# A change to a kernel

A Trainium2 kernel in raw Bass. Each change is traced through the code before it is run; then its result is given, and at the end why.

## The inputs

The reference program's inputs, by name, type and shape:

~~~text
x: float32 [3125, 64]
src: int32 [100000]
dst: int32 [100000]
edge_weight: float32 [100000]
L1_gnn_W_self: float32 [64, 64]
L1_gnn_b_self: float32 [64]
L1_gnn_W_neigh: float32 [64, 64]
L1_gnn_b_neigh: float32 [64]
L2_gnn_Wxz: float32 [3, 64, 64]
L2_gnn_bxz: float32 [64]
L2_gnn_Whz: float32 [3, 64, 64]
L2_gnn_bhz: float32 [64]
L2_gnn_Wxr: float32 [3, 64, 64]
L2_gnn_bxr: float32 [64]
L2_gnn_Whr: float32 [3, 64, 64]
L2_gnn_bhr: float32 [64]
L2_gnn_Wxh: float32 [3, 64, 64]
L2_gnn_bxh: float32 [64]
L2_gnn_Whh: float32 [3, 64, 64]
L2_gnn_bhh: float32 [64]
L3_gnn_qTrans: float32 [64, 64]
L3_gnn_kTrans: float32 [64, 64]
L3_gnn_vTrans: float32 [64, 64]
~~~

## The kernel

This version passes the check below. Parts that the changes do not touch are left out, as marked.

~~~python
from contextlib import ExitStack
import concourse.bass as bass
from concourse import mybir
P = 128
N = 3125
D = 64
E = 100000
HEADS = 4
HD = D // HEADS
T = -(-N // P)
NR = T * P
LAST = N - (T - 1) * P
EC = -(-E // P)
G = 8
GE = G * P
NG = -(-EC // G)
ECP = NG * G
FULL = E // EC
REST = E - FULL * EC
CELLS = NR * NR
PAD_SRC = NR - 1
BANK = 512
CHUNKS = [(c, min(BANK, NR - c)) for c in range(0, NR, BANK)]
PAIRS = T // 2
NPROP = 6
SMALL = 26
EPS = 1e-5
CLIP = 10.0
VW = 32
NPART = 6
QPART = [0, 0, 0, 1, 1, 2]
KPART = [0, 1, 2, 0, 1, 0]
ALU = mybir.AluOpType
ACT = mybir.ActivationFunctionType
AX = mybir.AxisListType
# ... lines 36 to 39 left out
def gnn_layers(nc, x, src, dst, edge_weight, W_self, b_self, W_neigh, b_neigh,
               Wxz, bxz, bhz, Wxh, bxh, bhh, qTrans, kTrans, vTrans, out):
    with ExitStack() as ctx:
        def sb(name, shape, dt, c=ctx):
            return c.enter_context(nc.sbuf_tensor(name, shape, dt))
        table = nc.dram_tensor("table", [CELLS + GE, 2], F32, kind="Internal").ap()
        keys_dram = nc.dram_tensor("keys_dram", [NG, P * G], F32, kind="Internal").ap()
        weights_dram = nc.dram_tensor("weights_dram", [NR, NR], F32, kind="Internal").ap()
        counts_dram = nc.dram_tensor("counts_dram", [NR, NR], F32, kind="Internal").ap()
# ... lines 49 to 59 left out
            "qk": sb("qk", [D, 2 * D], F32),
# ... lines 61 to 71 left out
def build_table(nc, c, k, sb, table, keys_dram, x, src, dst, edge_weight, W_self, b_self, W_neigh, b_neigh,
                Wxz, bxz, bhz, Wxh, bxh, bhh, qTrans, kTrans, vTrans):
    def sem(name):
        return c.enter_context(nc.semaphore(name))
# ... lines 76 to 84 left out
    earlier = sb("earlier", [P, P], BF16, c)
# ... lines 86 to 98 left out
    totals = c.enter_context(nc.psum_tensor("totals", [P, 2, BANK], F32))
    turned = c.enter_context(nc.psum_tensor("turned", [P, BANK], F32))
# ... lines 101 to 107 left out
    parts_ready, parts_g_ready = sem("parts_ready"), sem("parts_g_ready")
# ... lines 109 to 116 left out
    with nc.Block() as block:
        @block.sync
        def _(sp):
            sp.wait_ge(edges_cleared, 3)
            edge_dmas(sp, src_i, src)
            edge_dmas(sp, dst_i, dst)
            edge_dmas(sp, w_e, edge_weight)
            sp.wait_ge(small_cleared, 2)
            small = [(k["x"][:, 0:T - 1, :], x[0:(T - 1) * P].rearrange("(t p) f -> p t f", p=P)),
                     (k["x"][0:LAST, T - 1, :], x[(T - 1) * P:N]),
                     (self_in[:], W_self), (neigh_in[:, 0], W_neigh), (neigh_in[:, 1], W_neigh),
                     (k["qk"][:, 0:D], qTrans), (k["qk"][:, D:2 * D], kTrans), (k["v"][:], vTrans)]
            for g, w in enumerate((Wxz, Wxh)):
                cols = slice(g * D, (g + 1) * D)
                small += [(k["cheb0"][0:D, cols], w[0]), (cheb2_in[:, cols], w[2])]
                for half in range(2):
                    rows = slice(half * D, (half + 1) * D)
                    small += [(k["cheb1"][rows, cols], w[1]), (k["cheb2"][rows, cols], w[2])]
            for to, frm in small:
                sp.dma_start(to, frm).then_inc(small_landed, 16)
            row = slice(D, D + 1)
            for to, frm in ((k["w_self"][row, :], b_self), (bias_in[row, 0:D], b_neigh),
                            (k["cheb0"][row, 0:D], bxz), (bias_in[row, D:2 * D], bhz),
                            (k["cheb0"][row, D:2 * D], bxh), (bias_in[row, 2 * D:3 * D], bhh)):
                sp.dma_start(to, frm.rearrange("(a f) -> a f", a=1)).then_inc(small_landed, 16)
            sp.wait_ge(keys_ready, 1)
            sp.dma_start(keys_dram.rearrange("g (p j) -> p g j", j=G),
                         keys[:].rearrange("p (g j) -> p g j", j=G)).then_inc(keys_stored, 16)
            sp.wait_ge(keys_stored, 16)
            def load_row(g, b):
                sp.dma_start(key_row[:, b, :], keys_dram[bass.ds(g, 1), :].to_broadcast([P, GE])
                             ).then_inc(row_landed[b], 16)
            for b in range(2):
                load_row(b, b)
            with sp.Fori(1, NG // 2) as i:
                for b in range(2):
                    sp.wait_ge(compared, 2 * i - 1 + b)
                    load_row(2 * i + b, b)
        @block.scalar
        def _(act):
            act.wait_ge(zeros_ready, 1)
            cells2 = table[0:CELLS].rearrange("(t p c) two -> t p (c two)", p=P, c=NR)
            with act.Fori(0, T) as t:
                act.dma_start(cells2[bass.ds(t, 1)].rearrange("a p c -> (a p) c"), zeros[:]).then_inc(table_zeroed, 16)
            act.dma_start(table[CELLS:CELLS + GE].rearrange("(p j) two -> p (j two)", p=P),
                          zeros[:, 0:2 * G]).then_inc(table_zeroed, 16)
            act.wait_ge(turned_ready, 1)
            nc.scalar.copy(k["w_neigh"][:], turned[:, 0:D]).then_inc(turned_copied, 1)
            nc.scalar.copy(k["w_self"][0:D, :], turned[0:D, D:2 * D]).then_inc(turned_copied, 1)
            act.wait_ge(parts_ready, 1)
            def take_parts(g, b):
                nc.scalar.copy(parts_g[:, b].rearrange("p j c -> p (j c)"),
                               parts[:].rearrange("p j c -> p (j c)")[:, bass.ds(g * (G * 10), G * 10)]
                               ).then_inc(parts_g_ready, 1)
            for b in range(2):
                take_parts(b, b)
            with act.Fori(1, NG // 2) as i:
                for b in range(2):
                    act.wait_ge(totals_ready, 2 * i - 1 + b)
                    take_parts(2 * i + b, b)
# ... lines 177 to 179 left out
            def link(ins):
                steps[0] += 1
                ins.then_inc(dve_step, 1)
                dve.wait_ge(dve_step, steps[0])
# ... lines 184 to 247 left out
        def _(pe):
            pe.wait_ge(small_landed, 16 * SMALL)
            pe.wait_ge(pool_step, 4)
            nc.tensor.transpose(turned[:, 0:D], neigh_in[:].rearrange("p a f -> p (a f)"), k["ident"][0:D, 0:D])
            nc.tensor.transpose(turned[0:D, D:2 * D], self_in[:], k["ident"][0:D, 0:D]).then_inc(turned_ready, 1)
            with pe.Fori(0, NG // 2) as i:
                for b in range(2):
                    g = 2 * i + b
                    pe.wait_ge(totals_free, g + 1)
                    pe.wait_ge(parts_g_ready, g + 1)
                    pe.wait_ge(equal_ready, g + 1)
                    by_column = equal[b][:, 0:G * GE].rearrange("p (j q m) -> p j m q", j=G, m=G)
                    for m in range(G):
                        sums = totals[:, b, 8 * m:8 * m + 5]
                        for j in range(G):
                            flagged = 0 if j < m else 5
                            nc.tensor.matmul(sums, by_column[:, j, m, :], parts_g[:, b, j, flagged:flagged + 5],
                                             start=(j == 0), stop=False, skip_group_check=True)
                        ins = nc.tensor.matmul(sums[:, 4:5], equal_earlier[:, b, m, :], ones_bf[:, 0:1],
                                               start=False, stop=True, skip_group_check=True)
                    ins.then_inc(totals_ready, 1)
        @block.gpsimd
        def _(pool):
            nc.gpsimd.iota(dummy[:], pattern=[[P, G]], base=CELLS, channel_multiplier=1,
                           allow_small_or_imprecise_dtypes=True).then_inc(pool_step, 1)
            nc.gpsimd.iota(valid[:], pattern=[[1, ECP]], base=0, channel_multiplier=EC,
                           allow_small_or_imprecise_dtypes=True).then_inc(pool_step, 1)
            pool.wait_ge(small_cleared, 2)
            nc.gpsimd.affine_select(out=earlier[:], in_=ones_bf[:], compare_op=ALU.is_gt, fill=0.0, base=0,
                                    pattern=[[1, P]], channel_multiplier=-1).then_inc(pool_step, 1)
            pool.wait_ge(dve_step, 1)
            nc.gpsimd.affine_select(out=k["ident"][:], in_=ones_f[:], compare_op=ALU.is_equal, fill=0.0, base=0,
                                    pattern=[[-1, P]], channel_multiplier=1).then_inc(pool_step, 1)
            pool.wait_ge(zeros_ready, 1)
            nc.gpsimd.affine_select(out=k["fold"][:], in_=zeros[:, 0:D], compare_op=ALU.not_equal, fill=1.0, base=0,
                                    pattern=[[-1, D]], channel_multiplier=1).then_inc(pool_step, 1)
            pool.wait_ge(pool_step, 5)
            nc.gpsimd.affine_select(out=k["fold"][:], in_=k["fold"][:], compare_op=ALU.not_equal, fill=1.0, base=-D,
                                    pattern=[[-1, D]], channel_multiplier=1).then_inc(pool_step, 1)
            pool.wait_ge(table_zeroed, 16 * (T + 1))
            def scatter(b):
                for j in range(G):
                    nc.gpsimd.indirect_dma_start(
                        out=table, out_offset=bass.IndirectOffsetOnAxis(ap=cell[:, b, j:j + 1], axis=0),
                        in_=amount[:, b, j, :], in_offset=None, compute_op=ALU.add).then_inc(scattered, 16)
            pool.wait_ge(cells_ready, 1)
            pool.sem_inc(group_taken, 1)
            scatter(0)
            pool.wait_ge(cells_ready, 2)
            pool.wait_ge(scattered, 16 * G)
            pool.sem_inc(group_taken, 1)
            scatter(1)
            with pool.Fori(1, NG // 2) as i:
                for b in range(2):
                    pool.wait_ge(cells_ready, 2 * i + b + 1)
                    pool.wait_ge(scattered, (2 * i + b) * (16 * G))
                    pool.sem_inc(group_taken, 1)
                    scatter(b)
            pool.wait_ge(scattered, 16 * G * NG)
def split_table(nc, c, k, sb, table, weights_dram, counts_dram):
    def sem(name):
        return c.enter_context(nc.semaphore(name))
# ... lines 310 to 314 left out
    sums = c.enter_context(nc.psum_tensor("deg_sums", [P, 7, BANK], F32))
    nodes = c.enter_context(nc.psum_tensor("deg_nodes", [P, BANK], F32))
# ... lines 317 to 321 left out
    with nc.Block() as block:
        @block.sync
        def _(sp):
            rows = table[0:CELLS].rearrange("(t p c) two -> t p (c two)", p=P, c=NR)
            def load(t, b):
                sp.dma_start(cells[:, b].rearrange("p c two -> p (c two)"),
                             rows[bass.ds(t, 1)].rearrange("a p c -> (a p) c")).then_inc(landed[b], 16)
            def store(t, b):
                sp.wait_ge(w_split, t + 1)
                sp.dma_start(weights_dram[bass.ds(t * P, P), :], w_tile[:, b]).then_inc(stored[b], 16)
                sp.wait_ge(c_split, t + 1)
                sp.dma_start(counts_dram[bass.ds(t * P, P), :], c_tile[:, b]).then_inc(stored[b], 16)
            load(0, 0)
            load(1, 1)
            with sp.Fori(0, PAIRS - 1) as i:
                for b in range(2):
                    store(2 * i + b, b)
                    load(2 * i + 2 + b, b)
            store(T - 3, 0)
            load(T - 1, 0)
            store(T - 2, 1)
            store(T - 1, 0)
            sp.wait_ge(stored[0], 32 * (PAIRS + 1))
            sp.wait_ge(stored[1], 32 * PAIRS)
        @block.scalar
        def _(act):
            def split(t, i, b, first):
                act.wait_ge(landed[b], 16 * i + 16)
                if not first:
                    act.wait_ge(stored[b], 32 * i)
                nc.scalar.activation(w_tile[:, b], cells[:, b, :, 0], ACT.Copy,
                                     accum_out=k["deg_out"][:, bass.ds(t, 1)]).then_inc(w_split, 1)
            split(0, 0, 0, True)
            split(1, 0, 1, True)
            with act.Fori(1, PAIRS) as i:
                for b in range(2):
                    split(2 * i + b, i, b, False)
            split(T - 1, PAIRS, 0, False)
            act.wait_ge(degrees_added, T)
            for n, (c0, w) in enumerate(CHUNKS):
                ins = nc.scalar.copy(deg_row[:, c0:c0 + w], sums[0:1, n, 0:w])
            ins.then_inc(row_copied, 1)
        @block.vector
        def _(dve):
            nc.vector.memset(ones[:], 1.0).then_inc(ones_set, 1)
            nc.vector.memset(zero_row[:], 0.0).then_inc(ones_set, 1)
            def split(t, i, b, first):
                dve.wait_ge(landed[b], 16 * i + 16)
                if not first:
                    dve.wait_ge(stored[b], 32 * i)
                    dve.wait_ge(degrees_added, t - 1)
                nc.vector.tensor_copy(c_tile[:, b], cells[:, b, :, 1]).then_inc(c_split, 1)
            split(0, 0, 0, True)
            split(1, 0, 1, True)
            with dve.Fori(1, PAIRS) as i:
                for b in range(2):
                    split(2 * i + b, i, b, False)
            split(T - 1, PAIRS, 0, False)
            dve.wait_ge(turned, 1)
            nc.vector.tensor_copy(k["deg_in"][:], nodes[:, 0:T]).then_inc(deg_ready, 1)
            dve.wait_ge(deg_ready, 1)
        @block.tensor
        def _(pe):
            pe.wait_ge(ones_set, 2)
            for n, (c0, w) in enumerate(CHUNKS):
                nc.tensor.matmul(sums[0:1, n, 0:w], zero_row[:, 0:1], zero_row[:, 0:w], start=True, stop=False,
                                 skip_group_check=True)
            def add_up(t, b):
                pe.wait_ge(c_split, t + 1)
                for n, (c0, w) in enumerate(CHUNKS):
                    ins = nc.tensor.matmul(sums[0:1, n, 0:w], ones[:], c_tile[:, b, c0:c0 + w], start=False,
                                           stop=True, skip_group_check=True)
                ins.then_inc(degrees_added, 1)
            with pe.Fori(0, PAIRS) as i:
                for b in range(2):
                    add_up(2 * i + b, b)
            add_up(T - 1, 0)
            pe.wait_ge(row_copied, 1)
            for t in range(T):
                ins = nc.tensor.matmul(nodes[:, t:t + 1], deg_row[:, t * P:(t + 1) * P], ones[0:1, :], start=True,
                                       stop=True, skip_group_check=True)
            ins.then_inc(turned, 1)
def layer_norm(nc, dve, link, x, h, centred, stat, var_ready, std_ready, layer):
    whole = [P, T, D]
    link(nc.vector.tensor_reduce(stat[:, 0], x[:], AX.X, ALU.add))
    link(nc.vector.tensor_scalar(stat[:, 0], stat[:, 0], 1.0 / D, None, ALU.mult))
    link(nc.vector.tensor_tensor(centred[:], x[:], stat[:, 0].unsqueeze(2).to_broadcast(whole), ALU.subtract))
    link(nc.vector.tensor_tensor(h[:], centred[:], centred[:], ALU.mult))
    link(nc.vector.tensor_reduce(stat[:, 1], h[:], AX.X, ALU.add))
    nc.vector.tensor_scalar(stat[:, 1], stat[:, 1], 1.0 / D, EPS, ALU.mult, ALU.add).then_inc(var_ready, 1)
    dve.wait_ge(std_ready, layer + 1)
    link(nc.vector.reciprocal(stat[:, 0], stat[:, 2]))
    link(nc.vector.tensor_tensor(centred[:], centred[:], stat[:, 0].unsqueeze(2).to_broadcast(whole), ALU.mult))
    link(nc.vector.tensor_scalar(h[:], centred[:], 0.0, None, ALU.max))
def propagating_layers(nc, c, k, sb, weights_dram, counts_dram):
    def sem(name):
        return c.enter_context(nc.semaphore(name))
    x = k["x"]
    h, xs, tmp = sb("h", [P, T, D], F32, c), sb("xs", [P, T, D], F32, c), sb("tmp", [P, T, D], F32, c)
    stat = sb("stat", [P, 3, T], F32, c)
    acc = sb("acc", [P, T, D], F32, c)
    gate = sb("gate", [P, T, 2 * D], F32, c)
    h_t = sb("h_t", [D + 1, NR], F32, c)
# ... lines 425 to 427 left out
    clipped, scale = sb("deg_clipped", [P, 2, T], F32, c), sb("scale", [P, 5, T], F32, c)
    DINV, DIS, NDIS, INV, ROOT = range(5)
    zero_row = sb("zero_row_c", [1, BANK], BF16, c)
    banks = c.enter_context(nc.psum_tensor("banks", [P, 8, BANK], F32))
# ... lines 432 to 437 left out
    var_ready, std_ready = sem("var_ready"), sem("std_ready")
    deg_ready, root_ready = sem("deg_clipped_ready"), sem("deg_root_ready")
    h_ready, xs_ready = sem("h_ready"), sem("xs_ready")
# ... lines 441 to 444 left out
    USES = (PAIRS // 2 + 1, PAIRS // 2)
    with nc.Block() as block:
        @block.sync
        def _(sp):
            for prop in range(NPROP):
                matrix = (counts_dram if prop < 3 else weights_dram).rearrange("(t p) d -> p t d", p=P)
                with sp.Fori(0, PAIRS // 2) as i:
                    for b in range(2):
                        sp.wait_ge(slot_free[b], USES[b] * prop + i + 1)
                        sp.dma_start(tiles[:, b], matrix[:, bass.ds(4 * i + 2 * b, 2), :]
                                     ).then_inc(tiles_landed[b], 16)
                sp.wait_ge(slot_free[0], USES[0] * prop + USES[0])
                sp.dma_start(tiles[:, 0, 0], matrix[:, T - 1, :]).then_inc(tiles_landed[0], 16)
        @block.scalar
        def _(act):
            def root(layer):
                act.wait_ge(var_ready, layer + 1)
                nc.scalar.activation(stat[:, 2], stat[:, 1], ACT.Sqrt).then_inc(std_ready, 1)
            def copy_banks(stage, to, rows):
                act.wait_ge(banks_filled, order[stage] + 1)
                for n, (c0, w) in enumerate(CHUNKS):
                    ins = nc.scalar.copy(to[rows, c0:c0 + w], banks[rows, n, 0:w])
                ins.then_inc(banks_read, 1)
            def feed(prop):
                act.wait_ge(xs_ready, prop + 1)
                with act.Fori(0, PAIRS // 2) as i:
                    for b in range(2):
                        act.wait_ge(slot_free[b], USES[b] * prop + i + 1)
                        nc.scalar.copy(xs_pair[:, b], xs[:, bass.ds(4 * i + 2 * b, 2), :]).then_inc(pair_ready[b], 1)
                act.wait_ge(slot_free[0], USES[0] * prop + USES[0])
                nc.scalar.copy(xs_pair[:, 0, 0], xs[:, T - 1, :]).then_inc(pair_ready[0], 1)
                copy_banks(f"sums{prop}", y_t[:, 1 if prop == 5 else 0], slice(0, P))
            act.wait_ge(deg_ready, 1)
            nc.scalar.activation(scale[:, DINV:DIS + 1], clipped[:], ACT.Sqrt).then_inc(root_ready, 1)
            root(0)
            for prop in range(3):
                feed(prop)
            root(1)
            copy_banks("turn1", h_t, slice(0, D))
            feed(3)
            root(2)
            copy_banks("turn2", h_t, slice(0, D))
            feed(4)
            feed(5)
            act.wait_ge(gate_ready, 1)
            nc.scalar.activation(tmp[:], gate[:, :, 0:D], ACT.Sigmoid, scale=-1.0).then_inc(gate_done, 1)
            nc.scalar.activation(h[:], gate[:, :, D:2 * D], ACT.Tanh).then_inc(gate_done, 1)
        @block.vector
        def _(dve):
            steps = [0]
            def link(ins):
                steps[0] += 1
                ins.then_inc(dve_step, 1)
                dve.wait_ge(dve_step, steps[0])
            def nodes_of(stage, width=D, bank=0):
                dve.wait_ge(banks_filled, order[stage] + 1)
                return flat[:, bank * BANK:bank * BANK + T * width].rearrange("p (t f) -> p t f", f=width)
            def per_node(n, width=D):
                return scale[:, n].unsqueeze(2).to_broadcast([P, T, width])
            nc.vector.memset(zero_row[:], 0.0).then_inc(consts_set, 1)
            nc.vector.memset(h_t[D:D + 1, :], 1.0).then_inc(consts_set, 1)
            link(nc.vector.tensor_scalar(scale[:, ROOT], k["deg_out"][:], 0.0, None, ALU.is_gt))
            link(nc.vector.tensor_tensor(clipped[:, 1], k["deg_out"][:], scale[:, ROOT], ALU.mult))
            link(nc.vector.tensor_scalar(scale[:, INV], scale[:, ROOT], -1.0, 1.0, ALU.mult, ALU.add))
            link(nc.vector.tensor_tensor(clipped[:, 1], clipped[:, 1], scale[:, INV], ALU.max))
            nc.vector.tensor_scalar(clipped[:, 0], k["deg_in"][:], 1.0, None, ALU.max).then_inc(deg_ready, 1)
            dve.wait_ge(deg_ready, 1)
            link(nc.vector.reciprocal(scale[:, INV], clipped[:, 0]))
            dve.wait_ge(root_ready, 1)
            link(nc.vector.reciprocal(scale[:, DINV:DIS + 1], scale[:, DINV:DIS + 1]))
            link(nc.vector.tensor_tensor(scale[:, DIS], scale[:, DIS], scale[:, ROOT], ALU.mult))
            link(nc.vector.tensor_scalar(scale[:, NDIS], scale[:, DIS], -1.0, None, ALU.mult))
            link(nc.vector.tensor_scalar(scale[:, ROOT], k["deg_in"][:], 0.0, None, ALU.is_gt))
            link(nc.vector.tensor_tensor(scale[:, DINV], scale[:, DINV], scale[:, ROOT], ALU.mult))
            layer_norm(nc, dve, link, x, h, tmp, stat, var_ready, std_ready, 0)
            nc.vector.tensor_tensor(xs[:], h[:], per_node(DINV), ALU.mult).then_inc(xs_ready, 1)
            for prop in range(3):
                y = nodes_of(f"nodes{prop}")
                nc.vector.tensor_tensor(tmp[:], y, per_node(DINV), ALU.mult).then_inc(banks_read, 1)
                dve.wait_ge(banks_read, order[f"nodes{prop}"] + 1)
                if prop < 2:
                    nc.vector.tensor_tensor(xs[:], tmp[:], per_node(DINV), ALU.mult).then_inc(xs_ready, 1)
                link(nc.vector.tensor_tensor(acc[:], acc[:] if prop else h[:], tmp[:], ALU.add))
            link(nc.vector.scalar_tensor_tensor(x[:], acc[:], 0.25, x[:], ALU.mult, ALU.add))
            layer_norm(nc, dve, link, x, h, tmp, stat, var_ready, std_ready, 1)
            nc.vector.tensor_copy(xs[:], h[:]).then_inc(xs_ready, 1)
            own = nodes_of("linear3", bank=0)
            near = nodes_of("linear3", bank=4)
            link(nc.vector.tensor_tensor(x[:], own, x[:], ALU.add))
            nc.vector.tensor_tensor(tmp[:], near, per_node(INV), ALU.mult).then_inc(banks_read, 1)
            dve.wait_ge(banks_read, order["linear3"] + 1)
            link(nc.vector.tensor_tensor(x[:], x[:], tmp[:], ALU.add))
            layer_norm(nc, dve, link, x, h, tmp, stat, var_ready, std_ready, 2)
            nc.vector.tensor_tensor(xs[:], h[:], per_node(DIS), ALU.mult).then_inc(xs_ready, 1)
            y = nodes_of("nodes4")
            nc.vector.tensor_tensor(tmp[:], y, per_node(DIS), ALU.mult).then_inc(banks_read, 1)
            dve.wait_ge(banks_read, order["nodes4"] + 1)
            nc.vector.tensor_tensor(xs[:], tmp[:], per_node(NDIS), ALU.mult).then_inc(xs_ready, 1)
            near = nodes_of("gate_neigh", 2 * D)
            nc.vector.tensor_tensor(gate[:], near, per_node(NDIS, 2 * D), ALU.mult).then_inc(banks_read, 1)
            own = nodes_of("gate_self", 2 * D)
            dve.wait_ge(banks_read, order["gate_neigh"] + 1)
            nc.vector.tensor_tensor(gate[:], gate[:], own, ALU.add).then_inc(gate_ready, 1)
            dve.wait_ge(gate_done, 2)
            link(nc.vector.tensor_tensor(acc[:], tmp[:], h[:], ALU.mult))
            link(nc.vector.tensor_tensor(x[:], x[:], acc[:], ALU.add))
        @block.tensor
        def _(pe):
            def begin(stage):
                if order[stage]:
                    pe.wait_ge(banks_read, order[stage])
            def product(prop, turn=None):
# ... lines 557 to 578 left out
                nc.tensor.matmul(banks[0:1, 7, 0:1], zero_row[:, 0:1], zero_row[:, 0:1], start=True, stop=True,
                                 skip_group_check=True).then_inc(banks_filled, 1)
            def by_nodes(stage, terms, width, bank=0, last=True):
                for t in range(T):
                    to = flat[:, bank * BANK + t * width:bank * BANK + (t + 1) * width]
# ... lines 584 to 615 left out
def attention_layer(nc, c, k, sb, counts_dram, out):
    def sem(name):
        return c.enter_context(nc.semaphore(name))
    x = k["x"]
    h, tmp = sb("h_d", [P, T, D], F32, c), sb("tmp_d", [P, T, D], F32, c)
    stat = sb("stat_d", [P, 3, T], F32, c)
    h_t = sb("h_t_d", [D, NR], F32, c)
    qk_t = sb("qk_t", [P, NR], F32, c)
    part = sb("qk_part", [P, 3, NR], BF16, c)
    q6, k6 = sb("q6", [NPART * HD, HEADS, NR], BF16, c), sb("k6", [NPART * HD, HEADS, NR], BF16, c)
    v_all = sb("v_all", [P, T, HEADS, VW], F32, c)
    v_tile = sb("v_tile", [P, 2, HEADS * VW], F32, c)
    count = sb("count", [P, 2, 4, P], F32, c)
    e_att = sb("e_att", [P, HEADS, BANK], F32, c)
    p_att = sb("p_att", [P, 2, HEADS, BANK], F32, c)
    o_t = sb("o_t", [P, NR], F32, c)
    den = sb("den", [P, T, HEADS], F32, c)
    zero_row = sb("zero_row_d", [1, BANK], BF16, c)
    banks = c.enter_context(nc.psum_tensor("banks_d", [P, 8, BANK], F32))
    flat = banks[:].rearrange("p a b -> p (a b)")
    scores, count_t, acc = banks[:, 0:4], banks[:, 4:6], banks[:, 6]
    LO, HI = 4.5399929762484854e-05, 22026.465794806718
    dve_step, consts_set = sem("dve_step_d"), sem("consts_set_d")
    var_ready, std_ready = sem("var_ready_d"), sem("std_ready_d")
    h_ready, turned, h_t_ready = sem("h_ready_d"), sem("turned_d"), sem("h_t_ready")
    qk_ready, qk_copied, parts_ready = sem("qk_ready"), sem("qk_copied"), sem("qk_parts_ready")
    v_made, v_copied, rows_placed = sem("v_made"), sem("v_copied"), sem("rows_placed")
    count_landed = [sem(f"count_landed{b}") for b in range(2)]
    count_turned = [sem(f"count_turned{b}") for b in range(2)]
    v_ready = [sem(f"v_ready{b}") for b in range(2)]
    slot_used = [sem(f"slot_used{b}") for b in range(2)]
    v_taken = sem("v_taken")
    scored, expd = [sem(f"scored{f}") for f in range(2)], [sem(f"expd{f}") for f in range(2)]
    clipped, weighted = sem("clipped"), [sem(f"weighted{f}") for f in range(2)]
    acc_read = sem("acc_read")
    nodes_ready, out_ready, out_stored = sem("nodes_ready_d"), sem("out_ready"), sem("out_stored")
    SC = T // 4
    PLACED = 16 * 2 * NPART * HEADS
    def over_tiles(eng, c_reg, body):
        base, n0, n1 = c_reg * T, c_reg * (PAIRS + 1), c_reg * PAIRS
        with eng.Fori(0, PAIRS) as i:
            body(2 * i, 0, n0 + i, base + 2 * i)
            body(2 * i + 1, 1, n1 + i, base + 2 * i + 1)
        body(T - 1, 0, n0 + PAIRS, base + T - 1)
    def over_chunks(eng, chunk):
        with eng.Fori(0, SC) as ci:
            chunk(ci, 4)
        chunk(SC, T - 4 * SC)
    with nc.Block() as block:
        @block.sync
        def _(sp):
            sp.wait_ge(parts_ready, 1)
            for hd in range(HEADS):
                for n in range(NPART):
                    rows = slice(n * HD, (n + 1) * HD)
                    sp.dma_start(q6[rows, hd, :], part[hd * HD:(hd + 1) * HD, QPART[n], :]).then_inc(rows_placed, 16)
                    sp.dma_start(k6[rows, hd, :], part[D + hd * HD:D + (hd + 1) * HD, KPART[n], :]
                                 ).then_inc(rows_placed, 16)
            blocks = counts_dram.rearrange("(s p) d -> p s d", p=P)
            def chunk(ci, width):
                def load(t, b, n, u):
                    sp.wait_ge(count_turned[b], n + 1)
                    sp.dma_start(count[:, b, 0:width], blocks[:, bass.ds(4 * ci, width), bass.ds(t * P, P)]
                                 ).then_inc(count_landed[b], 16)
                over_tiles(sp, ci, load)
            over_chunks(sp, chunk)
            sp.wait_ge(out_ready, 1)
            sp.dma_start(out[0:(T - 1) * P].rearrange("(t p) f -> p t f", p=P), tmp[:, 0:T - 1]).then_inc(out_stored, 16)
            sp.dma_start(out[(T - 1) * P:N], tmp[0:LAST, T - 1]).then_inc(out_stored, 16)
            sp.wait_ge(out_stored, 32)
        @block.scalar
        def _(act):
            act.wait_ge(var_ready, 1)
            nc.scalar.activation(stat[:, 2], stat[:, 1], ACT.Sqrt).then_inc(std_ready, 1)
            act.wait_ge(turned, 1)
            for n, (c0, w) in enumerate(CHUNKS):
                ins = nc.scalar.copy(h_t[:, c0:c0 + w], banks[0:D, n, 0:w])
            ins.then_inc(h_t_ready, 1)
            act.wait_ge(qk_ready, 1)
            for n, (c0, w) in enumerate(CHUNKS):
                ins = nc.scalar.copy(qk_t[:, c0:c0 + w], banks[:, n, 0:w])
            ins.then_inc(qk_copied, 1)
            act.sem_inc(acc_read, 1)
            for f in range(2):
                act.sem_inc(expd[f], 1)
            def chunk(ci, width):
                def exps(t, b, n, u):
                    for f in range(2):
                        two = slice(2 * f, 2 * f + 2)
                        act.wait_ge(scored[f], u + 1)
                        act.wait_ge(weighted[f], u + 1)
                        nc.scalar.activation(e_att[:, two, 0:width * P], scores[:, two, 0:width * P], ACT.Exp
                                             ).then_inc(expd[f], 1)
                over_tiles(act, ci, exps)
                act.wait_ge(slot_used[0], (ci + 1) * (PAIRS + 1) + 1)
                nc.scalar.copy(o_t[:, bass.ds(ci * BANK, width * P)], acc[:, 0:width * P]).then_inc(acc_read, 1)
            over_chunks(act, chunk)
        @block.vector
        def _(dve):
            steps = [0]
            def link(ins):
                steps[0] += 1
                ins.then_inc(dve_step, 1)
                dve.wait_ge(dve_step, steps[0])
            nc.vector.memset(zero_row[:], 0.0).then_inc(consts_set, 1)
            link(nc.vector.memset(v_all[:], 0.0))
            link(nc.vector.memset(v_all[:, :, :, HD:HD + 1], 1.0))
            layer_norm(nc, dve, link, x, h, tmp, stat, var_ready, std_ready, 0)
            dve.sem_inc(h_ready, 1)
            dve.wait_ge(qk_copied, 1)
            link(nc.vector.tensor_copy(part[:, 0], qk_t[:]))
            link(nc.vector.tensor_tensor(qk_t[:], qk_t[:], part[:, 0], ALU.subtract))
            link(nc.vector.tensor_copy(part[:, 1], qk_t[:]))
            link(nc.vector.tensor_tensor(qk_t[:], qk_t[:], part[:, 1], ALU.subtract))
            nc.vector.tensor_copy(part[:, 2], qk_t[:]).then_inc(parts_ready, 1)
            dve.wait_ge(v_made, 1)
            nc.vector.tensor_copy(v_all[:, :, :, 0:HD],
                                  flat[:, 0:T * D].rearrange("p (t h f) -> p t h f", t=T, h=HEADS)).then_inc(v_copied, 1)
            for f in range(2):
                dve.sem_inc(weighted[f], 1)
            def chunk(ci, width):
                def weigh(t, b, n, u):
                    for f in range(2):
                        two = slice(2 * f, 2 * f + 2)
                        e = e_att[:, two, 0:width * P]
                        dve.wait_ge(expd[f], u + 2)
                        nc.vector.tensor_scalar(e, e, HI, LO, ALU.min, ALU.max).then_inc(clipped, 1)
                        if f == 0:
                            dve.wait_ge(count_turned[b], n + 2)
                            dve.wait_ge(slot_used[b], n + 1)
                        dve.wait_ge(clipped, 2 * u + f + 1)
                        nc.vector.tensor_tensor(p_att[:, b, two, 0:width * P], e,
                                                count_t[:, b, 0:width * P].unsqueeze(1).to_broadcast([P, 2, width * P]),
                                                ALU.mult).then_inc(weighted[f], 1)
                over_tiles(dve, ci, weigh)
            over_chunks(dve, chunk)
            dve.wait_ge(nodes_ready, 1)
            o = flat[:, 0:T * P].rearrange("p (t h f) -> p t h f", t=T, h=HEADS)
            link(nc.vector.tensor_scalar(den[:], o[:, :, :, HD], 1e-8, None, ALU.add))
            link(nc.vector.reciprocal(den[:], den[:]))
            link(nc.vector.tensor_tensor(tmp[:].rearrange("p t (h f) -> p (t h) f", h=HEADS),
                                         o[:, :, :, 0:HD].rearrange("p t h f -> p (t h) f"),
                                         den[:].rearrange("p t h -> p (t h)").unsqueeze(2).to_broadcast([P, T * HEADS, HD]),
                                         ALU.mult))
            nc.vector.tensor_tensor(tmp[:], tmp[:], x[:], ALU.add).then_inc(out_ready, 1)
        @block.gpsimd
        def _(pool):
            pool.wait_ge(v_copied, 1)
            def chunk(ci, width):
                def take(t, b, n, u):
                    pool.wait_ge(slot_used[b], n + 1)
                    pool.sem_inc(v_taken, 1)
                    nc.gpsimd.tensor_copy(v_tile[:, b], v_all[:, bass.ds(t, 1)].rearrange("p t h f -> p (t h f)")
                                          ).then_inc(v_ready[b], 1)
                over_tiles(pool, ci, take)
            over_chunks(pool, chunk)
        @block.tensor
        def _(pe):
            pe.wait_ge(h_ready, 1)
            for t in range(T):
                ins = nc.tensor.transpose(flat[0:D, t * P:(t + 1) * P], h[:, t, :], k["ident"][:])
            ins.then_inc(turned, 1)
            pe.wait_ge(h_t_ready, 1)
            for n, (c0, w) in enumerate(CHUNKS):
                ins = nc.tensor.matmul(banks[:, n, 0:w], k["qk"][:], h_t[:, c0:c0 + w], start=True, stop=True)
            ins.then_inc(qk_ready, 1)
            pe.wait_ge(qk_copied, 1)
            for t in range(T):
                ins = nc.tensor.matmul(flat[:, t * D:(t + 1) * D], h_t[:, t * P:(t + 1) * P], k["v"][:], start=True,
                                       stop=True, skip_group_check=True)
            ins.then_inc(v_made, 1)
            pe.wait_ge(v_copied, 1)
            pe.wait_ge(consts_set, 1)
            pe.wait_ge(rows_placed, PLACED)
            for b in range(2):
                pe.sem_inc(count_turned[b], 1)
                pe.sem_inc(slot_used[b], 1)
            def chunk(ci, width):
                W = width * P
                u0, n0, n1 = ci * T, ci * (PAIRS + 1), ci * PAIRS
                def score(t, b, n, u, slot_just_used=False):
                    for hd in range(HEADS):
                        f = hd // 2
                        if hd % 2 == 0:
                            pe.wait_ge(expd[f], u + 1)
                        ins = nc.tensor.matmul(scores[:, hd, 0:W], k6[:, hd, bass.ds(t * P, P)],
                                               q6[:, hd, bass.ds(ci * BANK, W)], start=True, stop=True)
                        if hd % 2:
                            ins.then_inc(scored[f], 1)
                    pe.wait_ge(count_landed[b], 16 * n + 16)
                    if slot_just_used:
                        pe.wait_ge(weighted[1], u + 1)
                    for s in range(width):
                        ins = nc.tensor.transpose(count_t[:, b, s * P:(s + 1) * P], count[:, b, s, :], k["ident"][:])
                    ins.then_inc(count_turned[b], 1)
                def add_values(b, n, u):
                    pe.wait_ge(v_ready[b], n + 1)
                    for f in range(2):
                        pe.wait_ge(weighted[f], u + 2)
                    for hd in range(HEADS):
                        ins = nc.tensor.matmul(acc[hd * VW:(hd + 1) * VW, 0:W], v_tile[:, b, hd * VW:(hd + 1) * VW],
                                               p_att[:, b, hd, 0:W], start=False, stop=True, skip_group_check=True)
                    ins.then_inc(slot_used[b], 1)
                pe.wait_ge(acc_read, ci + 1)
                nc.tensor.matmul(acc[:, 0:W], zero_row[:, 0:P], zero_row[:, 0:W], start=True, stop=False,
                                 skip_group_check=True)
                score(0, 0, n0, u0, slot_just_used=True)
                with pe.Fori(0, PAIRS) as i:
                    score(2 * i + 1, 1, n1 + i, u0 + 2 * i + 1)
                    add_values(0, n0 + i, u0 + 2 * i)
                    score(2 * i + 2, 0, n0 + i + 1, u0 + 2 * i + 2)
                    add_values(1, n1 + i, u0 + 2 * i + 1)
                add_values(0, n0 + PAIRS, u0 + T - 1)
            over_chunks(pe, chunk)
            pe.wait_ge(acc_read, SC + 2)
            for t in range(T):
                ins = nc.tensor.transpose(flat[:, t * P:(t + 1) * P], o_t[:, t * P:(t + 1) * P], k["ident"][:])
            ins.then_inc(nodes_ready, 1)
_INS = ["x", "src", "dst", "edge_weight", "L1_gnn_W_self", "L1_gnn_b_self", "L1_gnn_W_neigh", "L1_gnn_b_neigh",
        "L2_gnn_Wxz", "L2_gnn_bxz", "L2_gnn_bhz", "L2_gnn_Wxh", "L2_gnn_bxh", "L2_gnn_bhh",
        "L3_gnn_qTrans", "L3_gnn_kTrans", "L3_gnn_vTrans"]
def kernel(**inputs):
# ... lines 838 to 843 left out
    for name in _INS:
        a = _np.ascontiguousarray(inputs[name])
        arrays[f"in_{name}_dram"] = a
        args.append(nc.dram_tensor(f"in_{name}_dram", a.shape, _mybir.dt.from_np(a.dtype), kind="ExternalInput").ap())
    args.append(nc.dram_tensor("out_0_dram", (N, D), _mybir.dt.float32, kind="ExternalOutput").ap())
# ... lines 849 to 852 left out
~~~

## The check

Each version is built for the chip and then run in the instruction-level simulator with its race detector on. The run must end, and the outputs must be finite and agree with the reference within bounds. A version can fail by a data race, a semaphore race, a deadlock, NaN or inf, wrong values, a read of memory that it has not written, or a refusal by the build. The simulator fills memory that was never written with NaN and refuses most reads of bytes that still belong to an earlier tile.

## Change 1, to the kernel above

~~~diff
--- before.py
+++ after.py
@@ -616,6 +616,8 @@
 def attention_layer(nc, c, k, sb, counts_dram, out):
     def sem(name):
         return c.enter_context(nc.semaphore(name))
+    parts_dram = nc.dram_tensor("parts_dram", [3, 2, HEADS, HD, NR], BF16, kind="Internal").ap()
+    v_dram = nc.dram_tensor("v_dram", [T, P, HEADS * VW], F32, kind="Internal").ap()
     x = k["x"]
     h, tmp = sb("h_d", [P, T, D], F32, c), sb("tmp_d", [P, T, D], F32, c)
     stat = sb("stat_d", [P, 3, T], F32, c)
@@ -626,7 +628,8 @@
     v_all = sb("v_all", [P, T, HEADS, VW], F32, c)
     v_tile = sb("v_tile", [P, 2, HEADS * VW], F32, c)
     count = sb("count", [P, 2, 4, P], F32, c)
-    e_att = sb("e_att", [P, HEADS, BANK], F32, c)
+    count_s = sb("count_s", [P, 2, BANK], F32, c)
+    e_att = sb("e_att", [P, 2, HEADS, BANK], F32, c)
     p_att = sb("p_att", [P, 2, HEADS, BANK], F32, c)
     o_t = sb("o_t", [P, NR], F32, c)
     den = sb("den", [P, T, HEADS], F32, c)
@@ -639,18 +642,18 @@
     var_ready, std_ready = sem("var_ready_d"), sem("std_ready_d")
     h_ready, turned, h_t_ready = sem("h_ready_d"), sem("turned_d"), sem("h_t_ready")
     qk_ready, qk_copied, parts_ready = sem("qk_ready"), sem("qk_copied"), sem("qk_parts_ready")
-    v_made, v_copied, rows_placed = sem("v_made"), sem("v_copied"), sem("rows_placed")
-    count_landed = [sem(f"count_landed{b}") for b in range(2)]
+    parts_stored, rows_placed = sem("parts_stored"), sem("rows_placed")
+    v_made, v_copied, v_stored = sem("v_made"), sem("v_copied"), sem("v_stored")
+    tile_landed = [sem(f"tile_landed{b}") for b in range(2)]
     count_turned = [sem(f"count_turned{b}") for b in range(2)]
-    v_ready = [sem(f"v_ready{b}") for b in range(2)]
-    slot_used = [sem(f"slot_used{b}") for b in range(2)]
-    v_taken = sem("v_taken")
+    count_copied = [sem(f"count_copied{b}") for b in range(2)]
+    values_added = [sem(f"values_added{b}") for b in range(2)]
     scored, expd = [sem(f"scored{f}") for f in range(2)], [sem(f"expd{f}") for f in range(2)]
-    clipped, weighted = sem("clipped"), [sem(f"weighted{f}") for f in range(2)]
-    acc_read = sem("acc_read")
+    clipped = [sem(f"clipped{f}") for f in range(2)]
+    weighted = [[sem(f"weighted{f}{b}") for b in range(2)] for f in range(2)]
+    tile_taken, acc_read = sem("tile_taken"), sem("acc_read")
     nodes_ready, out_ready, out_stored = sem("nodes_ready_d"), sem("out_ready"), sem("out_stored")
     SC = T // 4
-    PLACED = 16 * 2 * NPART * HEADS
     def over_tiles(eng, c_reg, body):
         base, n0, n1 = c_reg * T, c_reg * (PAIRS + 1), c_reg * PAIRS
         with eng.Fori(0, PAIRS) as i:
@@ -661,22 +664,31 @@
         with eng.Fori(0, SC) as ci:
             chunk(ci, 4)
         chunk(SC, T - 4 * SC)
+    def heads_of(f):
+        return slice(2 * f, 2 * f + 2)
     with nc.Block() as block:
         @block.sync
         def _(sp):
-            sp.wait_ge(parts_ready, 1)
-            for hd in range(HEADS):
-                for n in range(NPART):
-                    rows = slice(n * HD, (n + 1) * HD)
-                    sp.dma_start(q6[rows, hd, :], part[hd * HD:(hd + 1) * HD, QPART[n], :]).then_inc(rows_placed, 16)
-                    sp.dma_start(k6[rows, hd, :], part[D + hd * HD:D + (hd + 1) * HD, KPART[n], :]
-                                 ).then_inc(rows_placed, 16)
+            sp.wait_ge(v_copied, 1)
+            sp.dma_start(v_dram.rearrange("t p f -> p t f"), v_all[:].rearrange("p t h f -> p t (h f)")).then_inc(v_stored, 16)
+            for n in range(3):
+                sp.wait_ge(parts_ready, n + 1)
+                sp.dma_start(parts_dram[n].rearrange("w h d n -> (w h d) n"), part[:, n]).then_inc(parts_stored, 16)
+            sp.wait_ge(parts_stored, 48)
+            for n in range(NPART):
+                rows = slice(n * HD, (n + 1) * HD)
+                sp.dma_start(q6[rows], parts_dram[QPART[n], 0].rearrange("h d n -> d h n")).then_inc(rows_placed, 16)
+                sp.dma_start(k6[rows], parts_dram[KPART[n], 1].rearrange("h d n -> d h n")).then_inc(rows_placed, 16)
+            sp.wait_ge(v_stored, 16)
             blocks = counts_dram.rearrange("(s p) d -> p s d", p=P)
             def chunk(ci, width):
                 def load(t, b, n, u):
                     sp.wait_ge(count_turned[b], n + 1)
                     sp.dma_start(count[:, b, 0:width], blocks[:, bass.ds(4 * ci, width), bass.ds(t * P, P)]
-                                 ).then_inc(count_landed[b], 16)
+                                 ).then_inc(tile_landed[b], 16)
+                    sp.wait_ge(values_added[b], n + 1)
+                    sp.dma_start(v_tile[:, b], v_dram[bass.ds(t, 1)].rearrange("a p f -> (a p) f")
+                                 ).then_inc(tile_landed[b], 16)
                 over_tiles(sp, ci, load)
             over_chunks(sp, chunk)
             sp.wait_ge(out_ready, 1)
@@ -689,26 +701,30 @@
             nc.scalar.activation(stat[:, 2], stat[:, 1], ACT.Sqrt).then_inc(std_ready, 1)
             act.wait_ge(turned, 1)
             for n, (c0, w) in enumerate(CHUNKS):
-                ins = nc.scalar.copy(h_t[:, c0:c0 + w], banks[0:D, n, 0:w])
-            ins.then_inc(h_t_ready, 1)
-            act.wait_ge(qk_ready, 1)
+                nc.scalar.copy(h_t[:, c0:c0 + w], banks[0:D, n, 0:w]).then_inc(h_t_ready, 1)
             for n, (c0, w) in enumerate(CHUNKS):
+                act.wait_ge(qk_ready, n + 1)
                 ins = nc.scalar.copy(qk_t[:, c0:c0 + w], banks[:, n, 0:w])
             ins.then_inc(qk_copied, 1)
             act.sem_inc(acc_read, 1)
             for f in range(2):
                 act.sem_inc(expd[f], 1)
+            for b in range(2):
+                act.sem_inc(count_copied[b], 1)
             def chunk(ci, width):
+                W = width * P
                 def exps(t, b, n, u):
+                    act.wait_ge(count_turned[b], n + 2)
+                    act.wait_ge(weighted[1][b], n + 1)
+                    nc.scalar.copy(count_s[:, b, 0:W], count_t[:, b, 0:W]).then_inc(count_copied[b], 1)
                     for f in range(2):
-                        two = slice(2 * f, 2 * f + 2)
                         act.wait_ge(scored[f], u + 1)
-                        act.wait_ge(weighted[f], u + 1)
-                        nc.scalar.activation(e_att[:, two, 0:width * P], scores[:, two, 0:width * P], ACT.Exp
+                        act.wait_ge(weighted[f][b], n + 1)
+                        nc.scalar.activation(e_att[:, b, heads_of(f), 0:W], scores[:, heads_of(f), 0:W], ACT.Exp
                                              ).then_inc(expd[f], 1)
                 over_tiles(act, ci, exps)
-                act.wait_ge(slot_used[0], (ci + 1) * (PAIRS + 1) + 1)
-                nc.scalar.copy(o_t[:, bass.ds(ci * BANK, width * P)], acc[:, 0:width * P]).then_inc(acc_read, 1)
+                act.wait_ge(values_added[0], (ci + 1) * (PAIRS + 1) + 1)
+                nc.scalar.copy(o_t[:, bass.ds(ci * BANK, W)], acc[:, 0:W]).then_inc(acc_read, 1)
             over_chunks(act, chunk)
         @block.vector
         def _(dve):
@@ -717,36 +733,36 @@
                 steps[0] += 1
                 ins.then_inc(dve_step, 1)
                 dve.wait_ge(dve_step, steps[0])
+            layer_norm(nc, dve, link, x, h, tmp, stat, var_ready, std_ready, 0)
+            dve.sem_inc(h_ready, 1)
             nc.vector.memset(zero_row[:], 0.0).then_inc(consts_set, 1)
             link(nc.vector.memset(v_all[:], 0.0))
-            link(nc.vector.memset(v_all[:, :, :, HD:HD + 1], 1.0))
-            layer_norm(nc, dve, link, x, h, tmp, stat, var_ready, std_ready, 0)
-            dve.sem_inc(h_ready, 1)
-            dve.wait_ge(qk_copied, 1)
-            link(nc.vector.tensor_copy(part[:, 0], qk_t[:]))
-            link(nc.vector.tensor_tensor(qk_t[:], qk_t[:], part[:, 0], ALU.subtract))
-            link(nc.vector.tensor_copy(part[:, 1], qk_t[:]))
-            link(nc.vector.tensor_tensor(qk_t[:], qk_t[:], part[:, 1], ALU.subtract))
-            nc.vector.tensor_copy(part[:, 2], qk_t[:]).then_inc(parts_ready, 1)
+            nc.vector.memset(v_all[:, :, :, HD:HD + 1], 1.0)
             dve.wait_ge(v_made, 1)
             nc.vector.tensor_copy(v_all[:, :, :, 0:HD],
                                   flat[:, 0:T * D].rearrange("p (t h f) -> p t h f", t=T, h=HEADS)).then_inc(v_copied, 1)
-            for f in range(2):
-                dve.sem_inc(weighted[f], 1)
+            dve.wait_ge(qk_copied, 1)
+            for n in range(3):
+                nc.vector.tensor_copy(part[:, n], qk_t[:]).then_inc(parts_ready, 1)
+                dve.wait_ge(parts_ready, n + 1)
+                if n < 2:
+                    link(nc.vector.tensor_tensor(qk_t[:], qk_t[:], part[:, n], ALU.subtract))
+            for b in range(2):
+                dve.sem_inc(weighted[0][b], 1)
             def chunk(ci, width):
+                W = width * P
                 def weigh(t, b, n, u):
                     for f in range(2):
-                        two = slice(2 * f, 2 * f + 2)
-                        e = e_att[:, two, 0:width * P]
+                        e = e_att[:, b, heads_of(f), 0:W]
                         dve.wait_ge(expd[f], u + 2)
-                        nc.vector.tensor_scalar(e, e, HI, LO, ALU.min, ALU.max).then_inc(clipped, 1)
+                        nc.vector.tensor_scalar(e, e, HI, LO, ALU.min, ALU.max).then_inc(clipped[f], 1)
                         if f == 0:
-                            dve.wait_ge(count_turned[b], n + 2)
-                            dve.wait_ge(slot_used[b], n + 1)
-                        dve.wait_ge(clipped, 2 * u + f + 1)
-                        nc.vector.tensor_tensor(p_att[:, b, two, 0:width * P], e,
-                                                count_t[:, b, 0:width * P].unsqueeze(1).to_broadcast([P, 2, width * P]),
-                                                ALU.mult).then_inc(weighted[f], 1)
+                            dve.wait_ge(count_copied[b], n + 2)
+                            dve.wait_ge(values_added[b], n + 1)
+                            dve.wait_ge(clipped[f], u + 1)
+                            nc.vector.tensor_tensor(p_att[:, b, heads_of(f), 0:W], e,
+                                                    count_t[:, b, 0:W].unsqueeze(1).to_broadcast([P, 2, W]),
+                                                    ALU.mult).then_inc(weighted[f][b], 1)
                 over_tiles(dve, ci, weigh)
             over_chunks(dve, chunk)
             dve.wait_ge(nodes_ready, 1)
@@ -760,14 +776,19 @@
             nc.vector.tensor_tensor(tmp[:], tmp[:], x[:], ALU.add).then_inc(out_ready, 1)
         @block.gpsimd
         def _(pool):
-            pool.wait_ge(v_copied, 1)
+            for b in range(2):
+                pool.sem_inc(weighted[1][b], 1)
             def chunk(ci, width):
-                def take(t, b, n, u):
-                    pool.wait_ge(slot_used[b], n + 1)
-                    pool.sem_inc(v_taken, 1)
-                    nc.gpsimd.tensor_copy(v_tile[:, b], v_all[:, bass.ds(t, 1)].rearrange("p t h f -> p (t h f)")
-                                          ).then_inc(v_ready[b], 1)
-                over_tiles(pool, ci, take)
+                W = width * P
+                def weigh(t, b, n, u):
+                    pool.wait_ge(count_copied[b], n + 2)
+                    pool.wait_ge(values_added[b], n + 1)
+                    pool.wait_ge(clipped[1], u + 1)
+                    pool.sem_inc(tile_taken, 1)
+                    nc.gpsimd.tensor_tensor(p_att[:, b, heads_of(1), 0:W], e_att[:, b, heads_of(1), 0:W],
+                                            count_s[:, b, 0:W].unsqueeze(1).to_broadcast([P, 2, W]),
+                                            ALU.mult).then_inc(weighted[1][b], 1)
+                over_tiles(pool, ci, weigh)
             over_chunks(pool, chunk)
         @block.tensor
         def _(pe):
@@ -775,10 +796,10 @@
             for t in range(T):
                 ins = nc.tensor.transpose(flat[0:D, t * P:(t + 1) * P], h[:, t, :], k["ident"][:])
             ins.then_inc(turned, 1)
-            pe.wait_ge(h_t_ready, 1)
             for n, (c0, w) in enumerate(CHUNKS):
-                ins = nc.tensor.matmul(banks[:, n, 0:w], k["qk"][:], h_t[:, c0:c0 + w], start=True, stop=True)
-            ins.then_inc(qk_ready, 1)
+                pe.wait_ge(h_t_ready, n + 1)
+                nc.tensor.matmul(banks[:, n, 0:w], k["qk"][:], h_t[:, c0:c0 + w], start=True, stop=True
+                                 ).then_inc(qk_ready, 1)
             pe.wait_ge(qk_copied, 1)
             for t in range(T):
                 ins = nc.tensor.matmul(flat[:, t * D:(t + 1) * D], h_t[:, t * P:(t + 1) * P], k["v"][:], start=True,
@@ -786,14 +807,14 @@
             ins.then_inc(v_made, 1)
             pe.wait_ge(v_copied, 1)
             pe.wait_ge(consts_set, 1)
-            pe.wait_ge(rows_placed, PLACED)
+            pe.wait_ge(rows_placed, 16 * 2 * NPART)
             for b in range(2):
                 pe.sem_inc(count_turned[b], 1)
-                pe.sem_inc(slot_used[b], 1)
+                pe.sem_inc(values_added[b], 1)
             def chunk(ci, width):
                 W = width * P
                 u0, n0, n1 = ci * T, ci * (PAIRS + 1), ci * PAIRS
-                def score(t, b, n, u, slot_just_used=False):
+                def score(t, b, n, u):
                     for hd in range(HEADS):
                         f = hd // 2
                         if hd % 2 == 0:
@@ -802,30 +823,29 @@
                                                q6[:, hd, bass.ds(ci * BANK, W)], start=True, stop=True)
                         if hd % 2:
                             ins.then_inc(scored[f], 1)
-                    pe.wait_ge(count_landed[b], 16 * n + 16)
-                    if slot_just_used:
-                        pe.wait_ge(weighted[1], u + 1)
+                    pe.wait_ge(tile_landed[b], 32 * n + 32)
+                    pe.wait_ge(weighted[0][b], n + 1)
+                    pe.wait_ge(count_copied[b], n + 1)
                     for s in range(width):
                         ins = nc.tensor.transpose(count_t[:, b, s * P:(s + 1) * P], count[:, b, s, :], k["ident"][:])
                     ins.then_inc(count_turned[b], 1)
-                def add_values(b, n, u):
-                    pe.wait_ge(v_ready[b], n + 1)
+                def add_values(b, n):
                     for f in range(2):
-                        pe.wait_ge(weighted[f], u + 2)
+                        pe.wait_ge(weighted[f][b], n + 2)
                     for hd in range(HEADS):
                         ins = nc.tensor.matmul(acc[hd * VW:(hd + 1) * VW, 0:W], v_tile[:, b, hd * VW:(hd + 1) * VW],
                                                p_att[:, b, hd, 0:W], start=False, stop=True, skip_group_check=True)
-                    ins.then_inc(slot_used[b], 1)
+                    ins.then_inc(values_added[b], 1)
                 pe.wait_ge(acc_read, ci + 1)
                 nc.tensor.matmul(acc[:, 0:W], zero_row[:, 0:P], zero_row[:, 0:W], start=True, stop=False,
                                  skip_group_check=True)
-                score(0, 0, n0, u0, slot_just_used=True)
+                score(0, 0, n0, u0)
                 with pe.Fori(0, PAIRS) as i:
                     score(2 * i + 1, 1, n1 + i, u0 + 2 * i + 1)
-                    add_values(0, n0 + i, u0 + 2 * i)
+                    add_values(0, n0 + i)
                     score(2 * i + 2, 0, n0 + i + 1, u0 + 2 * i + 2)
-                    add_values(1, n1 + i, u0 + 2 * i + 1)
-                add_values(0, n0 + PAIRS, u0 + T - 1)
+                    add_values(1, n1 + i)
+                add_values(0, n0 + PAIRS)
             over_chunks(pe, chunk)
             pe.wait_ge(acc_read, SC + 2)
             for t in range(T):
~~~

### Trace

**Step 1. The hunks in order.**
- Two DRAM tensors are added, `parts_dram` and `v_dram`.
- `count_s` is added, and `e_att` gains a slot dimension of 2.
- Semaphores: `tile_landed[b]` replaces `count_landed` and `v_ready`; `values_added[b]` replaces `slot_used`; `count_copied[b]`, `parts_stored` and `v_stored` are new; `clipped` is split by f, and `weighted` by f and b.
- `heads_of(f)` is added.
- SP stores v_all and the parts to DRAM, places q6/k6 with 12 DMAs, and loads `count` and `v_tile` per tile.
- ACT hands over h_t by chunk, takes qk by chunk and copies `count_t` to `count_s`.
- DVE: the memsets move after layer_norm, v is copied before the parts, and only f=0 is weighed.
- Pool weighs f=1.
- PE: chunked waits, new waits before the count transposes, and `add_values` without u.

**Step 2. Space.** Growth is 4096 (`count_s`) + 8192 (`e_att`) = 12288 bytes. The tensors of this function come to 12800+300+12800+12800+19200+51200+12800+1024+4096+4096+16384+16384+12800+400+1024 = 178108 bytes. The visible `k` entries are small (x 6400, ident 512, qk 512, cheb 512 each). The Trainium skill's SBUF page gives about 208 KiB usable, 212992 bytes. About 34 KB is left for `k`, part of whose list is left out. No pressure appears.

**Step 3. The h_t/qk chunks.** Could PE overwrite a bank that ACT still reads? The PE transposes fill banks 0..6 and then inc `turned`. ACT copies bank n and incs `h_t_ready`; PE waits n+1 before writing bank n. For n=0, ACT may be on bank 1 while PE writes bank 0: different banks. ACT waits `qk_ready` n+1 before it reads bank n, while PE may write bank n+1. At n=6, both are one bank of 128 columns. `qk_copied` follows the last copy, and PE waits for it before the v matmuls write banks 0..3 (1600 columns). The bank rule holds.

**Step 4. v_all.** DVE zeroes it (linked), sets column HD to 1.0 with no increment, waits `v_made`, then copies columns 0..15 and incs `v_copied`. Does the SP DMA see the ones? The ones memset and the copy touch disjoint bytes (column 16 against 0..15), so no hazard lies between them. For SP, the memset must be complete when the later copy's increment fires. The PSUM page calls the VectorE queue strict FIFO, and engine-attached updates fire on completion. The data-dependence warning on the VectorE page concerns a next op that reads the previous output; the copy reads PSUM only. The copy also waits behind transposes, matmuls and ACT copies. Whether the detector compares interleaved columns by exact bytes is not shown; by actual bytes there is no conflict.

**Step 5. Parts.** n=0: part[:,0] is written, `parts_ready` 1, waited, then the subtraction writes qk_t and is linked. n=1 is the same; n=2 is a copy only. SP waits n+1 before storing part[:,n], and DVE never rewrites that slice. Three stores make `parts_stored` 48, and the wait for 48 means all three have landed, which the DMA page requires between a DRAM write and a dependent read. Layout: partitions are (w h d) with q at 0..63 and k at 64..127, matching the old `part[D + hd*HD...]`. `q6[rows]` is [16,4,3200] and the source "d h n" is [16,4,3200]. Rows 0..95 of all heads are written by 6 DMAs for each tensor. `rows_placed` reaches 12*16 = 192 = 16*2*NPART. PE's wait is exact.

**Step 6. v_dram.** The store [P,25,128] covers every byte. `sp.wait_ge(v_stored, 16)` stands before the first `v_tile` load. v_all is fully initialised. Closed.

**Step 7. Start order, deadlock?** DVE: layer_norm, `h_ready`, v_all, waits `v_made`. PE reaches `v_made` through ACT's `qk_copied`, which needs nothing more of DVE. Then come `v_copied`, the parts, the SP placement and PE's 192. SP's first load waits `count_turned[0]` 1, which PE gives after the placement. No cycle.

**Step 8. Shared `tile_landed[b]`.** Two DMAs inc one semaphore; can a wait be met early? For b=0, n=0 the wait is 32. The next count load waits `count_turned[0]` >= 2, which PE issues after that wait, so no third DMA can be in flight. n=1: 64. The last of chunk 0 is t=24, n=12: wait 416. Chunk 1 t=0 has n=13: wait 448. For b=1 the last n in chunk 0 is 11 and the next is 12 = PAIRS. Both DMAs must be whole at every wait.

**Step 9. SP against PE in the loop.** PE runs score(0), score(1), add(0), score(2), add(1), and so on. load(2) needs `values_added[0]` >= 2, from add(0), before score(2) waits 64. load(3) needs add(1), before score(3). Chunk end: score(24), add(23), add(24), then the next score(0), whose load needs `values_added[0]` >= 14 = 1+13. Closed, and the same condition protects `v_tile` from being overwritten while read.

**Step 10. Count banks (4, 5).** ACT reads bank 4+b after `count_turned[b]` n+2; DVE reads it only after `count_copied[b]` n+2, so the two reads do not coincide. PE rewrites it after `weighted[0][b]` n+1 and `count_copied[b]` n+1. At n=0 both are the initial 1; at n=1 both need 2, so tile 0's readers are done. Pool touches only `count_s`, so PSUM is not reached by GpSimd. `count_s` is rewritten after `weighted[1][b]` n+1, Pool's previous use. Closed.

**Step 11. e_att and scores.** ACT writes e_att[b,f] after `weighted[f][b]` n+1. For f=1 that is Pool's multiply, which itself waited `clipped[1]` u+1, so DVE's clip is covered. DVE clips after `expd[f]` u+2 (initial 1 plus u+1). PE rewrites scores at `expd[f]` u+1. p_att is written after `values_added[b]` n+1; PE reads after both `weighted` n+2. The multiply is inside `if f == 0`, with heads 2 and 3 supplied by Pool: all four heads are covered. Pool's operands are fp32 SBUF and legal; DVE takes one PSUM input.

**Step 12. Cycles in steady state.** PE score(2) transposes need DVE's tile 0, which needs ACT's tile 0 copy and exps, which need score(0) complete. ACT's tile t copy needs score(t)'s transposes, which do not need exps of t. DVE tile 2 needs add(0), before score(2) on PE. No circle.

**Step 13. Chunk and kernel end.** ACT waits `values_added[0]` (ci+1)*13+1, exact after the last add, then reads bank 6. PE waits `acc_read` ci+1 before zeroing, and finally 8 = 1+7. The final transposes overwrite banks 0..6 after all ACT and DVE reads, which were waited through `weighted` and `acc_read`. The last chunk, width 1, gives W=128 everywhere.

**Step 14. Weighing.** No fault was found. The riskiest new access is the second reader of `count_t`; it is closed by `dve.wait_ge(count_copied[b], n + 2)` and PE's `pe.wait_ge(weighted[0][b], n + 1)`. The remaining doubt is the unsignalled ones memset, resting on VectorE's in-order queue and disjoint bytes. The forecast is a pass.

Verdict before the run: it passes the check (chance of passing: 84 in 100).

### Result

The version passed the check.

## Why change 1 passed

A near version failed with a data race:

~~~text
PsumBankConflict: PSUM bank conflict (core 0): DVE READ(banks_d) and the earlier Activation READ(banks_d) both use PSUM bank 4, partitions 0-31, and nothing orders them: the earlier instruction is Activation instruction #316 and engine DVE is only synchronized with Activation instructions through #314.
Prior Instruction I-2483 : ACT TensorCopy wait:S[count_turned0]>=R[Activation_tmp_2480] out=[dt.float32@count_s_set:[[1024, 128], [1, 512]]] in=[dt.float32@banks_d_set+2048:[[4096, 128], [1, 512]]]  update:S[count_copied0]++1
[cut]
~~~

From that version to this one:

~~~diff
--- before.py
+++ after.py
@@ -715,4 +715,7 @@
                 W = width * P
                 def exps(t, b, n, u):
+                    act.wait_ge(count_turned[b], n + 2)
+                    act.wait_ge(weighted[1][b], n + 1)
+                    nc.scalar.copy(count_s[:, b, 0:W], count_t[:, b, 0:W]).then_inc(count_copied[b], 1)
                     for f in range(2):
                         act.wait_ge(scored[f], u + 1)
@@ -720,6 +723,4 @@
                         nc.scalar.activation(e_att[:, b, heads_of(f), 0:W], scores[:, heads_of(f), 0:W], ACT.Exp
                                              ).then_inc(expd[f], 1)
-                    act.wait_ge(count_turned[b], n + 2)
-                    nc.scalar.copy(count_s[:, b, 0:W], count_t[:, b, 0:W]).then_inc(count_copied[b], 1)
                 over_tiles(act, ci, exps)
                 act.wait_ge(values_added[0], (ci + 1) * (PAIRS + 1) + 1)
@@ -757,5 +758,5 @@
                         nc.vector.tensor_scalar(e, e, HI, LO, ALU.min, ALU.max).then_inc(clipped[f], 1)
                         if f == 0:
-                            dve.wait_ge(count_turned[b], n + 2)
+                            dve.wait_ge(count_copied[b], n + 2)
                             dve.wait_ge(values_added[b], n + 1)
                             dve.wait_ge(clipped[f], u + 1)
~~~

The weak place is `count_t`. In the original kernel's tile loop only VectorE read those banks; now ScalarE reads them too, for `nc.scalar.copy(count_s[:, b, 0:W], count_t[:, b, 0:W])`. The rule is stated by the PSUM page and applied by the message: two engines may not access one bank in the same quadrant at once, two reads included.

In the near version ScalarE made this copy after both exps, and for the counts VectorE waited only on `count_turned[b]`, which TensorE increments; its other waits (`expd[0]`, `values_added[b]`, `clipped[0]`) do not cover the copy either. Nothing ordered the two readers, so the checker named a DVE READ against the ACT TensorCopy in bank 4. The message says VectorE was synchronized through Activation #314, while the copy is #316. That fits `expd[0]` being the last ScalarE signal it had waited for, with the second exp between (likely).

Here VectorE waits `count_copied[b]` at n + 2, which the copy increments on completion, so its read starts after the copy. The reverse side is closed as well: the next copy into the slot waits for `count_turned[b]`, and TensorE gives that only after `weighted[0][b]` n+1 and `count_copied[b]` n+1. Moving the copy ahead of the exps puts the signal VectorE needs early in the tile. The added `weighted[1][b]` wait keeps `count_s` from being rewritten while GpSimd reads it; in the near version the exp's own wait on that semaphore stood before the copy.

The trace in hindsight. The forecast was right. Step 10 decided it: it found the second reader of `count_t` and ordered it by `count_copied[b]` n+2, then closed TensorE's rewrite with both waits. Recounted: 178108 bytes, `rows_placed` 192, `tile_landed` 32, 64, 416 and 448, `values_added[0]` 14, `acc_read` 8. The result settles, for the checker, the doubt in step 4 about the ones memset that carries no increment, and the space question in step 2, which depended partly on the left-out list of `k`. It does not prove the first on a chip.

To carry over. When a change gives a PSUM bank a second reading engine, check that one reader waits for the other's completion, directly or through another engine's waits, and that the writer's next pass is behind both reads in the same way; a shared wait on the producer does not order the two reads.
